# A change to a kernel

A Trainium2 kernel in raw Bass. Each change is traced through the code before it is run; then its result is given, and at the end why.

## The kernel

This version passes the check below. Parts that the changes do not touch are left out, as marked.

~~~python
from contextlib import ExitStack
import numpy as np
import concourse.bass as bass
from concourse import mybir
F32 = mybir.dt.float32
BF16 = mybir.dt.bfloat16
ALU = mybir.AluOpType
ACT = mybir.ActivationFunctionType
AX_X = mybir.AxisListType.X
P = 128
Q_PARTS = (0, 0, 1, 0, 2, 1)
K_PARTS = (0, 1, 0, 2, 0, 1)
# ... lines 13 to 18 left out
B_COLS = 640 + 8 * 128
# ... lines 20 to 36 left out
        for part in range(3):
# ... lines 38 to 42 left out
    def wait_ge(self, sem, value):
        name = sem.name
        if value > self.passed.get(name, 0):
            self.e.wait_ge(sem, value)
            self.passed[name] = value
def semaphores(nc, ctx, stage, names):
    return {n: ctx.enter_context(nc.semaphore(f"{stage}_{n}")) for n in names.split()}
class Net:
    def __init__(self, nc, ctx, B, L, D):
        self.nc, self.B, self.L, self.D = nc, B, L, D
        self.T = L // P
        sb = lambda n, s, d=F32: ctx.enter_context(nc.sbuf_tensor(n, s, d))
# ... lines 55 to 61 left out
        self.mean_var = sb("mean_var", [P, B * self.T, 2])
        self.rstd = sb("rstd", [P, B * self.T])
        self.banks = [ctx.enter_context(nc.psum_tensor(f"bank{i}", [P, 512], F32)) for i in range(8)]
        self.ident = self.cf[:, F_IDENT:F_IDENT + P]
        self.ones = self.cf[:, F_ONES:F_ONES + P]
# ... lines 67 to 81 left out
    for tt in range(2):
# ... lines 83 to 89 left out
STACK = 6 * HD
# ... lines 91 to 94 left out
    for pair in range(2):
# ... lines 96 to 101 left out
UNITS = units_of_group()
N_UNITS = len(UNITS)
# ... lines 104 to 106 left out
ATTEND = ((3,), (2,), (1, 0))
BACK_LAG = 10
TURN_SLOT = 3
S_BUFS, INV_BUFS, PROB_BUFS = 11, 3, 13
# ... lines 111 to 117 left out
def attended_by(n):
    g, u = divmod(n, N_UNITS)
    part = max(k for k, blocks in enumerate(ATTEND) for _, ib, _ in UNITS[u] if ib in blocks)
    return 3 * g + part + 1
def product(e, net, n, bank, qs, ks, rows, mask, stacks=2):
# ... lines 123 to 132 left out
def attend(e, g, part, o_bank, values_ones, prob, bufs=PROB_BUFS, stacks=2):
# ... lines 134 to 146 left out
        half, at = divmod(n, HALF_UNITS)
# ... lines 148 to 155 left out
class AttentionWeights:
    def __init__(self, net, ctx, kind, args):
        self.net, self.kind, self.args = net, kind, args
        sb = lambda n, s: ctx.enter_context(net.nc.sbuf_tensor(f"{kind}_{n}", s, F32))
        D = net.D
# ... lines 161 to 171 left out
    def load(self, q):
        a, D = self.args, self.net.D
# ... lines 174 to 190 left out
def load_start(net, ctx, x_dram, cf_dram, cb_dram, weights):
    nc = net.nc
    net.x_loaded = [ctx.enter_context(nc.semaphore(f"x{b}_loaded")) for b in range(net.B)]
    s = semaphores(nc, ctx, "start", "const_b const_f")
    with nc.sbuf_tensor("stage_b", [P, B_COLS], F32) as stage, nc.Block() as block:
# ... lines 196 to 223 left out
    g, at = divmod(n - RATIO_GROUP, N_UNITS)
    return g if at == 0 and 0 <= g < groups else None
def ratio_row_at(n, rows):
    for step, at in enumerate(RATIO_ROW):
# ... lines 228 to 243 left out
def ratio_attention(net, w):
    nc, B, L, D, T = net.nc, net.B, net.L, net.D, net.T
    halves, total = 2 * B, 2 * B * HALF_UNITS
    post = ratio_post_uses(total)
    with ExitStack() as ctx:
        s = semaphores(nc, ctx, "ratio", RATIO_SEMS)
        sb = lambda n, sh, d=F32: ctx.enter_context(nc.sbuf_tensor(f"ratio_{n}", sh, d))
        qs = sb("q_stack", [P, 2, HALF, L], BF16)
        ks = sb("k_stack", [P, 2, HALF, L], BF16)
        xnT = sb("xn_T", [P, 2, L])
        xn = sb("xn", [P, 2, D])
# ... lines 255 to 268 left out
        sq = sb("squares", [P, 2, L])
# ... lines 270 to 275 left out
        bk = net.banks
        den_bank, dot_banks, exp_banks, o_bank, prep_bank, post_bank = bk[0], bk[1:3], bk[3:5], bk[5], bk[6], bk[7]
        sides = "qk"
        gathered = lambda half: (s[f"gathered{half % 2}"], 16 * 14 * (half // 2 + 1))
        def pe(q):
            e = q.e
            def turn_x(b, pair):
                use = ratio_prep(b, f"x{pair}")
                q.wait_ge(s["xn"], 2 * b + pair + 1)
                q.wait_ge(s["prep_read"], use - 1)
                turn_blocks(e, prep_bank, lambda t: xn[:, t % 2, :], pair, net.ident).then_inc(s["prep_filled"])
# ... lines 287 to 372 left out
            for n in range(total + 2 * HALF_UNITS):
# ... lines 374 to 390 left out
                g, part = divmod(n - BACK_LAG - N_UNITS, N_UNITS)
# ... lines 392 to 396 left out
        def act(q):
            e = q.e
            def inverse_root(n):
                wd = width(UNITS[n % N_UNITS])
                to = inv[:, n % INV_BUFS, 0:wd]
# ... lines 402 to 418 left out
            def keep_x(b, pair):
                q.wait_ge(s["prep_filled"], ratio_prep(b, f"x{pair}"))
                e.activation(xnT[:, :, pair * 256:(pair + 1) * 256],
                             prep_bank[:, :].rearrange("p (c t) -> p c t", c=2), ACT.Copy).then_inc(s["prep_read"])
# ... lines 423 to 465 left out
        def dve(q):
            e = q.e
            def normal(b, pair):
                q.wait_ge(net.x_loaded[b], 16)
                q.wait_ge(s["rstd"], b + 1)
                q.wait_ge(s["bn_aggr"], b + 1)
                q.wait_ge(s["prep_filled"], ratio_prep(b, "x0") if pair else ratio_prep(b - 1, "x1") if b else 0)
                for tt in range(2):
                    t = b * T + 2 * pair + tt
                    i = e.tensor_scalar(xn[:, tt, :], net.x[:, t, :], net.mean_var[:, t, 0:1],
                                        net.rstd[:, t:t + 1], ALU.subtract, ALU.mult)
                i.then_inc(s["xn"])
# ... lines 478 to 542 left out
            def add_row(b, pair):
                xs = net.x[:, b * T + 2 * pair:b * T + 2 * pair + 2, :]
# ... lines 545 to 560 left out
            ones = lambda stack: stack[STACK:P, :, :, :].rearrange("p s h t -> p (s h t)").bitcast(F32)
# ... lines 562 to 565 left out
            for n in range(total + 2 * HALF_UNITS):
# ... lines 567 to 584 left out
                g, part = divmod(n - BACK_LAG - N_UNITS, N_UNITS)
                if 0 <= g < total // N_UNITS and part == len(ATTEND) - 1:
                    keep_group(g)
        def pool(q):
# ... lines 589 to 595 left out
            def split_maxima(pair):
                ms = pair % M_BUFS
                part = lambda k: m_parts[:, ms, 8 * k:8 * k + 8]
# ... lines 599 to 617 left out
            ones = lambda stack: stack[STACK:P, :, :, :].rearrange("p s h t -> p (s h t)").bitcast(F32)
# ... lines 619 to 704 left out
ZEROED_LAG = 18
FOLD_PROBS = 11
STACKS, FOLDS, TURNED = 3, 8, 3
# ... lines 708 to 711 left out
    g, at = divmod(n - GROUPS_FROM, N_UNITS)
    return g if at == 0 and 0 <= g < groups else None
def row_at(n, rows):
    for step, at in enumerate(ROW_STEPS):
# ... lines 716 to 726 left out
        b, at = row_at(n, total // HALF_UNITS // 2)
# ... lines 728 to 737 left out
        half, at = divmod(n, HALF_UNITS)
# ... lines 739 to 747 left out
def zeroed_attention(net, w):
    nc, B, L, D, T = net.nc, net.B, net.L, net.D, net.T
    halves, total = 2 * B, 2 * B * HALF_UNITS
    post = fold_uses(total)
    prep = zeroed_prep_uses(B)
    with ExitStack() as ctx:
        s = semaphores(nc, ctx, "zeroed", ZEROED_SEMS)
        sb = lambda n, sh, d=F32: ctx.enter_context(nc.sbuf_tensor(f"zeroed_{n}", sh, d))
        qs = sb("q_stack", [P, STACKS, HALF, L], BF16)
        ks = sb("k_stack", [P, STACKS, HALF, L], BF16)
        xnT = sb("xn_T", [P, 2, L])
        xn = sb("xn", [P, 2, D])
# ... lines 760 to 778 left out
        bk = net.banks
        dot_banks, exp_banks, o_bank, prep_bank, post_bank = bk[0:3], bk[3:5], bk[5], bk[6], bk[7]
# ... lines 781 to 784 left out
        def pe(q):
            e = q.e
            def turn_x(b, pair):
                q.wait_ge(s["xn"], 2 * b + pair + 1)
                q.wait_ge(s["prep_read"], prep["x", b, pair] - 1)
                turn_blocks(e, prep_bank, lambda t: xn[:, t % 2, :], pair, net.ident).then_inc(s["prep_filled"])
# ... lines 791 to 839 left out
            def turn_row(b, pair):
                q.wait_ge(s["o_tok"], 4 * b + 4)
                q.wait_ge(s["post_read"], post["turned", b, pair] - 1)
                turn_blocks(e, post_bank, lambda t: o_tok[:, t, :], pair, net.ident).then_inc(s["post_filled"])
# ... lines 844 to 867 left out
            for n in range(total + 4 * HALF_UNITS):
# ... lines 869 to 883 left out
                g, part = divmod(n - ZEROED_LAG - N_UNITS, N_UNITS)
                if 0 <= g < total // N_UNITS and part < len(ATTEND):
# ... lines 886 to 888 left out
                    attend(e, g, part, o_bank, values_ones, prob, FOLD_PROBS, STACKS).then_inc(s["attended"])
        def act(q):
            e = q.e
            def root(b):
                cols = slice(b * T, (b + 1) * T)
                q.wait_ge(s["bn_aggr"], b + 1)
                e.activation(net.rstd[:, cols], net.mean_var[:, cols, 1], ACT.Ln, bias=net.eps_ln[:, :]).then_inc(s["log_var"])
                q.wait_ge(s["log_var"], b + 1)
                e.activation(net.rstd[:, cols], net.rstd[:, cols], ACT.Exp, scale=-0.5).then_inc(s["rstd"])
            def keep_x(b, pair):
                q.wait_ge(s["prep_filled"], prep["x", b, pair])
                e.activation(xnT[:, :, pair * 256:(pair + 1) * 256],
                             prep_bank[:, :].rearrange("p (c t) -> p c t", c=2), ACT.Copy).then_inc(s["prep_read"])
            def split(half, side):
# ... lines 903 to 905 left out
                e.activation(parts[:, side, 0, :], prep_bank[:, :], ACT.Identity, bias=w.bias_qk[:, side:side + 1]).then_inc(s["hi"])
            def keep_suffix(half):
                q.wait_ge(s["prep_filled"], prep["s", half])
                q.wait_ge(s["masked_part"], 2 * (half - STACKS) + 2)
                e.activation(suffix[:, half % STACKS, :, :], prep_bank[:, :].rearrange("p (t d) -> p t d", t=T),
                             ACT.Copy).then_inc(s["prep_read"])
            def masked_weight(pair):
# ... lines 913 to 915 left out
                e.activation(c_masked[:, ms, :], neg[:, ms, :], ACT.Exp, scale=0.25).then_inc(s["c_masked"])
            def exponential(n):
# ... lines 918 to 921 left out
                e.activation(prob[:, n % FOLD_PROBS, 0:wd], exp_banks[n % 2][:, 0:wd], ACT.Exp, scale=0.25).then_inc(s["prob"])
# ... lines 923 to 932 left out
            def keep_group(g):
# ... lines 934 to 936 left out
                e.activation(o_group[:, :], o_bank[:, :], ACT.Copy).then_inc(s["o_group"])
            def keep_row(b, pair):
                q.wait_ge(s["post_filled"], post["turned", b, pair])
                e.activation(oT[:, :, :], post_bank[:, :].rearrange("p (c t) -> p c t", c=2), ACT.Copy).then_inc(s["post_read"])
# ... lines 941 to 958 left out
            for n in range(total + 4 * HALF_UNITS):
# ... lines 960 to 971 left out
                g, part = divmod(n - ZEROED_LAG - N_UNITS, N_UNITS)
                if 0 <= g < total // N_UNITS and part == len(ATTEND) - 1:
                    keep_group(g)
        def dve(q):
            e = q.e
            def normal(b, pair):
                q.wait_ge(s["rstd"], b + 1)
                q.wait_ge(s["bn_aggr"], b + 1)
                q.wait_ge(s["prep_filled"], prep["x", b, 0] if pair else prep["x", b - 1, 1] if b else 0)
                for tt in range(2):
                    t = b * T + 2 * pair + tt
                    i = e.tensor_scalar(xn[:, tt, :], net.x[:, t, :], net.mean_var[:, t, 0:1],
                                        net.rstd[:, t:t + 1], ALU.subtract, ALU.mult)
                i.then_inc(s["xn"])
            def split(half, side):
# ... lines 987 to 989 left out
                e.scalar_tensor_tensor(out=rest[:, :], in0=prep_bank[:, :], scalar=w.bias_qk[:, side:side + 1],
                                       in1=parts[:, side, 0, :], op0=ALU.add, op1=ALU.subtract).then_inc(s["prep_read"])
# ... lines 992 to 1012 left out
            def keep_maxima(pair):
                q.wait_ge(s["post_filled"], post["maxima", pair])
                q.wait_ge(*folded(pair - TURNED))
                e.tensor_copy(mT[:, pair % TURNED, :], post_bank[0:8 * FOLD_ROWS, 0:P // 2].bitcast(BF16)).then_inc(s["post_read"])
            def finish_group(g):
# ... lines 1018 to 1024 left out
                e.tensor_tensor(rec[:, :, :], view[:, :, :, HD], cnt, ALU.add).then_inc(s["den_sum"])
                e.tensor_tensor(sums, view[:, :, :, 0:HD], sums, ALU.add).then_inc(s["post_read"])
# ... lines 1027 to 1030 left out
                if b:
                    q.wait_ge(s["post_filled"], post["turned", b - 1, 1])
                e.tensor_tensor(out, sums, rec[:, :, :].unsqueeze(3).to_broadcast([P, T, GROUP, HD]), ALU.mult).then_inc(s["o_tok"])
            def add_row(b, pair):
                xs = net.x[:, b * T + 2 * pair:b * T + 2 * pair + 2, :]
                q.wait_ge(s["post_filled"], post["projected", b, pair])
                q.wait_ge(s["x_bias"], b + 1)
                e.tensor_tensor(xs, post_bank[:, :].rearrange("p (t d) -> p t d", t=2), xs, ALU.add).then_inc(s["post_read"])
# ... lines 1039 to 1075 left out
        def pool(q):
            e = q.e
            def split(half, side):
                q.wait_ge(s["mid"], 2 * half + side + 1)
                e.tensor_tensor(parts[:, side, 2, :], rest[:, :], parts[:, side, 1, :], ALU.subtract).then_inc(s["lo"])
            def masked_part(g):
# ... lines 1082 to 1084 left out
                for k in range(2):
# ... lines 1086 to 1089 left out
                    i = e.tensor_tensor(c_cnt[:, g % 2, :, 2 * k:2 * k + 2], c,
                                        net.cf[:, F_COUNT:F_COUNT + T].unsqueeze(2).to_broadcast([P, T, 2]), ALU.mult)
                i.then_inc(s["masked_part"])
            def split_maxima(pair):
                ms = pair % FOLDS
                part = lambda k: m_parts[:, pair % TURNED, 8 * k:8 * k + 8]
                q.wait_ge(s["maxima"], (pair + 1) * PAIR_UNITS)
                q.wait_ge(s["c_masked"], pair - FOLDS + 1)
                e.tensor_scalar(neg[:, ms, :], mx[:, ms, :], 0.0, -1.0, ALU.max, ALU.mult).then_inc(s["m_neg"])
# ... lines 1099 to 1103 left out
                e.tensor_copy(part(0), neg[:, ms, :]).then_inc(s["m_hi"])
                q.wait_ge(s["m_hi"], pair + 1)
                e.tensor_tensor(m_rest[:, :], neg[:, ms, :], part(0), ALU.subtract).then_inc(s["m_rest"])
                q.wait_ge(s["m_rest"], pair + 1)
                e.tensor_copy(part(1), m_rest[:, :]).then_inc(s["m_mid"])
                q.wait_ge(s["m_mid"], pair + 1)
                e.tensor_tensor(part(2), m_rest[:, :], part(1), ALU.subtract).then_inc(s["m_lo"])
            def prepare(half, at):
                if half + 2 < halves and at in Z_SPLIT_AT:
                    split(half + 2, Z_SPLIT_AT.index(at))
# ... lines 1114 to 1119 left out
            for n in range(total + 4 * HALF_UNITS):
# ... lines 1121 to 1127 left out
                if step == 0:
                    q.wait_ge(w.sem, w.loaded)
                    q.wait_ge(s["xn"], 2 * b + 2)
                    e.tensor_tensor(net.xb(b), net.xb(b), w.bias_o[:, :].unsqueeze(1).to_broadcast([P, T, D]),
                                    ALU.add).then_inc(s["x_bias"])
                g, part = divmod(n - ZEROED_LAG - N_UNITS, N_UNITS)
                if 0 <= g < total // N_UNITS and part == len(ATTEND) - 1:
                    masked_part(g)
        def sp(q):
            e = q.e
            def send_parts(half, side):
# ... lines 1139 to 1142 left out
                for part in range(3):
                    e.dma_start(part_dram[side][half % 2][part].rearrange("d h t -> h d t"),
                                parts[:, side, part, :]).then_inc(s[f"parts_{sides[side]}"], 16)
            def gather(half):
# ... lines 1147 to 1151 left out
                for stack, side, order in ((qs, 0, Q_PARTS), (ks, 1, K_PARTS)):
                    for strip, part in enumerate(order):
                        e.dma_start(stack[strip * HD:(strip + 1) * HD, dst, :, :],
                                    part_dram[side][st][part]).then_inc(sem, 16)
# ... lines 1156 to 1159 left out
            for n in range(total):
                half, at = divmod(n, HALF_UNITS)
                if half + 2 < halves:
                    if at in Z_SPLIT_AT:
                        send_parts(half + 2, Z_SPLIT_AT.index(at))
# ... lines 1165 to 1173 left out
            @block.vector
            def _(e):
                dve(Seq(e))
            @block.gpsimd
            def _(e):
                pool(Seq(e))
            @block.tensor
            def _(e):
                pe(Seq(e))
F = 1024
FC = F // P
# ... lines 1185 to 1196 stand in the diff
    nc, B, L, D, T = net.nc, net.B, net.L, net.D, net.T
    n_slots = B * FC
    PREP_AT = {"xa": 1, "xb": 2, "rank": 3}
    W_FIRST, TURNS = 17, 16
    def weight_step(n):
        b, f = divmod(n, FC)
        if b < B - 1:
            return 4 * b + f - 4 if f >= 4 else -1
        return 4 * (B - 1) + f if f < FC else -1
    order = [(0, "xa"), (0, "xb"), (0, "rank")]
    for n in range(n_slots):
        b, f = divmod(n, FC)
        for what, at in PREP_AT.items():
# ... lines 1210 to 1218 left out
    with ExitStack() as ctx:
        sb = lambda n, s, d=F32: ctx.enter_context(nc.sbuf_tensor(n, s, d))
        sems = semaphores(nc, ctx, "lowrank", """std scale xn prep_filled prep_read weights x_bias up gelu down
            rank_out post_filled post_read """ + TERNARY_SEMS)
        s = sems
        scale = sb("lowrank_x_scale", [P, B * T])
        xn = sb("lowrank_xn", [P, 2, D])
        xnT = sb("lowrank_xn_T", [P, 2, 2, L])
        hidden = sb("lowrank_hidden", [P, H_BUFS, L])
        u1 = sb("lowrank_u1", [P, 2, RANK])
        v1 = sb("lowrank_v1", [RANK, F])
        u2 = sb("lowrank_u2", [P, FC, RANK])
        v2 = sb("lowrank_v2_twice", [P, D])
        b1 = sb("lowrank_b1", [P, FC])
        b2 = sb("lowrank_b2", [P, D])
        rank_in = sb("lowrank_rank_in", [RANK, 2, L])
        rank_sums = sb("lowrank_rank_out", [P, 2, L])
        n_w = F * D // P
# ... lines 1237 to 1240 left out
        bk = net.banks
        h_banks, prep_bank, post_bank, down_banks = bk[0:2], bk[2], bk[3], bk[4:8]
        loaded = 16 * 7
        turns = [(0, row, col) for col in range(2) for row in range(0, 8, 2)] + [(1, 0, col) for col in range(8)]
        def pe(q):
            e = q.e
            def turn_x(b, pair):
                q.wait_ge(s["xn"], 2 * b + pair + 1)
                q.wait_ge(s["prep_read"], prep[b, ("xa", "xb")[pair]] - 1)
                turn_blocks(e, prep_bank, lambda t: xn[:, t % 2, :], pair, net.ident).then_inc(s["prep_filled"])
            def rank(b):
                q.wait_ge(s["weights"], loaded)
                q.wait_ge(s["prep_read"], prep[b, "rank"] - 1)
                for c in range(2):
                    i = e.matmul(prep_bank[0:RANK, :], u1[:, c, :], xnT[:, b % 2, c, :], start=(c == 0), stop=(c == 1))
                i.then_inc(s["prep_filled"])
            def prepare(b, f):
                if f in (1, 2):
                    turn_x(b, f - 1)
                if f == 3:
                    rank(b)
            def quantise(step):
                if step in (5, 10):
                    k = step // 10
                    q.wait_ge(s["w_abs_row"], k + 1)
                    q.wait_ge(s["prep_read"], prep["sum", k] - 1)
# ... lines 1267 to 1273 stand in the diff
                        i = e.transpose(prep_bank[:, j * P:(j + 1) * P],
                                        w_pos[:, k, (row + j) * cols + col * P:(row + j) * cols + (col + 1) * P], net.ident)
                    i.then_inc(s["prep_filled"])
            def up(n):
                b, f = divmod(n, FC)
                q.wait_ge(s["prep_read"], prep[b, "rank"])
                q.wait_ge(s["gelu"], n - 1)
                e.matmul(h_banks[n % 2][:, :], v1[:, f * P:(f + 1) * P], rank_in[:, b % 2, :],
                         start=True, stop=True).then_inc(s["up"])
            def down(n):
                b, f = divmod(n, FC)
                q.wait_ge(s["gelu"], n + 1)
                q.wait_ge(s["rank_out"], b - 3)
                for k in range(2):
                    i = e.matmul(down_banks[b % 4][k * RANK:(k + 1) * RANK, :], u2[:, f - 1 + k, :],
                                 hidden[:, (n - 1 + k) % H_BUFS, :], start=(f == 1), stop=(f == FC - 1), skip_group_check=True)
                i.then_inc(s["down"])
            def out(b, pair):
                q.wait_ge(s["rank_out"], b + 1)
                q.wait_ge(s["post_read"], post(b, pair) - 1)
                for tt in range(2):
                    t = 2 * pair + tt
                    i = e.matmul(post_bank[:, tt * D:(tt + 1) * D], rank_sums[:, b % 2, t * P:(t + 1) * P], v2[:, :],
# ... lines 1297 to 1300 left out
            for n in range(n_slots + FC):
                b, f = divmod(n, FC)
                if n < n_slots:
                    up(n)
                m = n - DOWN_LAG
                if 0 <= m < n_slots and m % 2:
                    down(m)
                if b + 1 < B:
                    prepare(b + 1, f)
                if n < n_slots:
# ... lines 1311 to 1313 left out
        def act(q):
            e = q.e
            e.activation(scale[:, :], net.mean_var[:, :, 1], ACT.Sqrt, bias=net.eps_ln[:, :]).then_inc(s["std"])
            for n in range(n_slots):
                b, f = divmod(n, FC)
                q.wait_ge(s["weights"], loaded)
                q.wait_ge(s["up"], n + 1)
                q.wait_ge(s["down"], (n - H_BUFS) // 2 + 1)
                e.activation(hidden[:, n % H_BUFS, :], h_banks[n % 2][:, :], ACT.Gelu_apprx_tanh,
                             bias=b1[:, f:f + 1]).then_inc(s["gelu"])
                step = weight_step(n) - W_FIRST
                if 0 <= step < TURNS:
                    k, row, col = turns[step]
                    q.wait_ge(s["prep_filled"], prep["turn", step])
                    dst = (ternary.up, ternary.down)[k]
                    e.activation(dst[:, col, row * P:(row + 2) * P], prep_bank[:, 0:2 * P], ACT.Copy).then_inc(s["prep_read"])
        def dve(q):
            e = q.e
            def normal(b, pair):
                q.wait_ge(s["scale"], 1)
                q.wait_ge(s["prep_filled"], prep[b, "xa"] if pair else prep[b - 1, "xb"] if b else 0)
                for tt in range(2):
                    t = b * T + 2 * pair + tt
                    i = e.tensor_scalar(xn[:, tt, :], net.x[:, t, :], net.mean_var[:, t, 0:1], scale[:, t:t + 1],
                                        ALU.subtract, ALU.mult)
                i.then_inc(s["xn"])
            def keep_x(b, pair):
                q.wait_ge(s["prep_filled"], prep[b, ("xa", "xb")[pair]])
                if b >= 2:
                    q.wait_ge(s["prep_read"], prep[b - 2, "rank"])
                e.tensor_copy(xnT[:, b % 2, :, pair * 256:(pair + 1) * 256],
                              prep_bank[:, :].rearrange("p (c t) -> p c t", c=2)).then_inc(s["prep_read"])
            def keep_rank(b):
                q.wait_ge(s["prep_filled"], prep[b, "rank"])
                q.wait_ge(s["up"], (b - 1) * FC)
                e.tensor_copy(rank_in[:, b % 2, :], prep_bank[0:RANK, :]).then_inc(s["prep_read"])
            def prepare(b, f):
                if f in (1, 2):
                    keep_x(b, f - 1)
                if f < 2:
                    normal(b, f)
                if f == 3:
                    keep_rank(b)
            def quantise(step):
                if step in (1, 3):
                    k = step // 2
                    q.wait_ge(s[("up_loaded", "down_loaded")[k]], 16)
                    e.scalar_tensor_tensor(out=w_pos[:, k, :], in0=w_loaded[:, k, :], scalar=-1.0, in1=w_loaded[:, k, :],
                                           op0=ALU.mult, op1=ALU.max).then_inc(s["w_abs"])
                if step in (2, 4):
                    k = step // 2 - 1
                    q.wait_ge(s["w_abs"], k + 1)
                    e.tensor_reduce(w_th[:, k, 0:1], w_pos[:, k, :], AX_X, ALU.add).then_inc(s["w_abs_row"])
                if step in (5, 10):
                    k = step // 10
                    q.wait_ge(s["prep_filled"], prep["sum", k])
                    e.tensor_scalar(w_th[:, k, 1:2], prep_bank[:, 0:1], 1.0 / (F * D), 0.5, ALU.mult, ALU.mult).then_inc(s["prep_read"])
                    q.wait_ge(s["prep_read"], prep["sum", k])
                    e.tensor_scalar(w_th[:, k, 2:3], w_th[:, k, 1:2], -1.0, None, ALU.mult).then_inc(s["neg_threshold"])
            def keep_sums(b):
                q.wait_ge(s["down"], 4 * b + 4)
                q.wait_ge(s["post_filled"], 2 * (b - 1))
                e.tensor_copy(rank_sums[:, b % 2, :], down_banks[b % 4][:, :]).then_inc(s["rank_out"])
            def add(b, pair):
                xs = net.x[:, b * T + 2 * pair:b * T + 2 * pair + 2, :]
                q.wait_ge(s["post_filled"], post(b, pair))
                q.wait_ge(s["x_bias"], b + 1)
                e.tensor_tensor(xs, post_bank[:, :].rearrange("p (t d) -> p t d", t=2), xs, ALU.add).then_inc(s["post_read"])
            zeroed.zero(q)
            q.wait_ge(s["std"], 1)
            e.reciprocal(scale[:, :], scale[:, :]).then_inc(s["scale"])
            for f in range(4):
                prepare(0, f)
            for n in range(n_slots + FC):
                b, f = divmod(n, FC)
                if b + 1 < B:
                    prepare(b + 1, f)
                if n < n_slots:
# ... lines 1392 to 1394 left out
                if b and f in (4, 5):
                    add(b - 1, f - 4)
        def pool(q):
            e = q.e
            def bias(b):
                q.wait_ge(s["weights"], loaded)
                q.wait_ge(s["xn"], 2 * b + 2)
                e.tensor_tensor(net.xb(b), net.xb(b), b2[:, :].unsqueeze(1).to_broadcast([P, T, D]), ALU.add).then_inc(s["x_bias"])
            def quantise(step):
                k, i = divmod(step - 5, 5)
                if k not in (0, 1):
                    return
                w, pos, neg = w_loaded[:, k, :], w_pos[:, k, :], w_neg[:, k, :]
                if i == 0:
                    q.wait_ge(s["prep_read"], prep["sum", k])
                    e.tensor_scalar(pos, w, w_th[:, k, 1:2], None, ALU.is_gt).then_inc(s["w_above"])
                    q.wait_ge(s["neg_threshold"], k + 1)
                    e.tensor_scalar(neg, w, w_th[:, k, 2:3], None, ALU.is_lt).then_inc(s["w_below"])
                if i == 2:
# ... lines 1414 to 1425 stand in the diff
                if b + 1 < B and f == 3:
                    bias(b + 1)
                quantise(weight_step(n))
        def sp(q):
            e = q.e
            e.dma_start(u1[:, :, :], args["U1"].rearrange("(c p) r -> p c r", p=P)).then_inc(s["weights"], 16)
            e.dma_start(v1[:, :], args["V1"]).then_inc(s["weights"], 16)
            e.dma_start(u2[:, :, :], args["U2"].rearrange("(f p) r -> p f r", p=P)).then_inc(s["weights"], 16)
            for k in range(2):
                e.dma_start(v2[k * RANK:(k + 1) * RANK, :], args["V2"]).then_inc(s["weights"], 16)
            e.dma_start(b1[:, :], args["b1"].rearrange("(f p) -> p f", p=P), allow_slow_non_contiguous=True).then_inc(s["weights"], 16)
            e.dma_start(b2[:, :], args["b2"].partition_broadcast(P)).then_inc(s["weights"], 16)
            for k, (name, rows) in enumerate((("w_up", 8), ("w_down", 2))):
                e.dma_start(w_loaded[:, k, :].rearrange("p (g n) -> p g n", g=rows),
                            ternary.args[name].rearrange("(g p) n -> p g n", p=P)).then_inc(s[("up_loaded", "down_loaded")[k]], 16)
            zeroed.load(q)
        with nc.Block() as block:
            @block.sync
            def _(e):
                sp(Seq(e))
            @block.scalar
            def _(e):
                act(Seq(e))
            @block.vector
            def _(e):
                dve(Seq(e))
            @block.gpsimd
            def _(e):
                pool(Seq(e))
# ... lines 1455 to 1506 stand in the diff
            turn_x(0, 1)
            for n in range(n_slots + FC):
# ... lines 1509 to 1575 stand in the diff
            q.wait_ge(s["scale"], 1)
            e.tensor_tensor(rms[:, :], rms[:, :], scale[:, :], ALU.mult).then_inc(s["rms"])
            q.wait_ge(s["rms"], 1)
            e.tensor_scalar(rms[:, :], rms[:, :], 1e-8, None, ALU.add).then_inc(s["rms"])
            q.wait_ge(s["rms"], 2)
# ... lines 1581 to 1605 stand in the diff
                        q.wait_ge(s["h_summed"], summed(n) - 1)
                    e.tensor_tensor(total[:, b % 2, :], total[:, b % 2, :], sq[:, n % 2, :], ALU.add).then_inc(s["h_summed"])
# ... lines 1608 to 1614 stand in the diff
        with nc.Block() as block:
            @block.sync
            def _(e):
                sp(Seq(e))
            @block.scalar
            def _(e):
                act(Seq(e))
            @block.vector
            def _(e):
                dve(Seq(e))
            @block.gpsimd
# ... lines 1626 to 1630 left out
def two_layer_kernel(nc, a, out):
    B, L, D = a["L0_attn_x"].shape
    with ExitStack() as ctx:
        net = Net(nc, ctx, B, L, D)
# ... lines 1635 to 1640 left out
        ternary = TernaryWeights(net, ctx, {k: a[f"L1_ffn_{k}"] for k in ("w_up", "w_down")})
        zeroed = AttentionWeights(net, ctx, "zeroed", {
            "w_in": a["L1_attn_Wqkv"], "b_in": a["L1_attn_bqkv"],
            "w_o": a["L1_attn_Wr"], "b_o": a["L1_attn_br"]})
        lowrank_feed_forward(net, {k: a[f"L0_ffn_{k}"] for k in ("U1", "V1", "b1", "U2", "V2", "b2")}, ternary, zeroed)
        zeroed_attention(net, zeroed)
        ternary_feed_forward(net, ternary, out)
# ... lines 1648 to 1664 left out
~~~

## The check

Each version is built for the chip and then run in the instruction-level simulator with its race detector on. The run must end, and the outputs must be finite and agree with the reference within bounds. A version can fail by a data race, a semaphore race, a deadlock, NaN or inf, wrong values, a read of memory that it has not written, or a refusal by the build. The simulator fills memory that was never written with NaN and refuses most reads of bytes that still belong to an earlier tile. The race detector takes semaphore waits and drains, with what follows from them, as order. Queue order serves between TensorE's matmuls and transposes, except in the row-tile case below; on another engine it does not order a compute instruction's write after an earlier compute instruction's read, whatever the distance. It also counts as data races, when nothing orders them, two engines on one PSUM bank and 32-partition quadrant, reads included; two matmuls from different row tiles of one tiling mode into one bank and quadrant; and two Pool instructions in which different Q7 cores both read or both write the same 16 partitions, the cores being counted from each operand's start partition. A wait on an engine's compute instruction covers its earlier compute instructions. Most reads of SBUF or PSUM bytes last written under another tensor's name are refused, padding included.

## Change 1, to the kernel above

~~~diff
--- before.py
+++ after.py
@@ -1185,12 +1185,11 @@
 RANK = 64
 DOWN_LAG = 2
 H_BUFS = 4
-TERNARY_SEMS = """up_loaded down_loaded w_abs w_abs_row w_abs_sum threshold neg_threshold w_above w_below w_t
-    w_t_less w_q"""
+TERNARY_SEMS = "up_loaded down_loaded w_abs w_abs_row neg_threshold w_above w_below w_t"
 class TernaryWeights:
     def __init__(self, net, ctx, args):
         self.net, self.args = net, args
-        sb = lambda n, s: ctx.enter_context(net.nc.sbuf_tensor(f"ternary_{n}", s, F32))
+        sb = lambda n, s: ctx.enter_context(net.nc.sbuf_tensor(f"ternary_{n}", s, BF16))
         self.up = sb("w_up_T", [P, 2, F])
         self.down = sb("w_down_T", [P, FC, net.D])
 def lowrank_feed_forward(net, args, ternary, zeroed):
@@ -1267,7 +1266,7 @@
                     e.matmul(prep_bank[:, 0:1], net.ones, w_th[:, k, 0:1], start=True, stop=True).then_inc(s["prep_filled"])
                 if W_FIRST <= step < W_FIRST + TURNS:
                     k, row, col = turns[step - W_FIRST]
-                    q.wait_ge(s["w_q"], k + 1)
+                    q.wait_ge(s["w_t"], k + 1)
                     q.wait_ge(s["prep_read"], prep["turn", step - W_FIRST] - 1)
                     cols = (2, 8)[k] * P
                     for j in range(2):
@@ -1414,12 +1413,6 @@
                     q.wait_ge(s["w_above"], k + 1)
                     q.wait_ge(s["w_below"], k + 1)
                     e.tensor_tensor(pos, pos, neg, ALU.subtract).then_inc(s["w_t"])
-                if i == 3:
-                    q.wait_ge(s["w_t"], k + 1)
-                    e.tensor_tensor(pos, pos, w, ALU.subtract).then_inc(s["w_t_less"])
-                if i == 4:
-                    q.wait_ge(s["w_t_less"], k + 1)
-                    e.tensor_tensor(pos, pos, w, ALU.add).then_inc(s["w_q"])
             bias(0)
             for n in range(n_slots):
                 b, f = divmod(n, FC)
@@ -1455,52 +1448,65 @@
             @block.tensor
             def _(e):
                 pe(Seq(e))
+T_LAG = 3
+H_BANKS = 3
+T_XN_AT, T_TURN_AT, T_SPLIT_AT, T_SUMS_AT, T_SCALE_AT, T_FINISH_AT = (0, 2), (1, 4), (2, 5), 5, 5, 6
 def ternary_feed_forward(net, ternary, result):
     nc, B, L, D, T = net.nc, net.B, net.L, net.D, net.T
     n_slots = B * FC
     with ExitStack() as ctx:
         sb = lambda n, s, d=F32: ctx.enter_context(nc.sbuf_tensor(f"ternary_{n}", s, d))
-        s = semaphores(nc, ctx, "ternary", """std scale rms xn turned xnT up gelu h_squared h_summed down h_rows h_rms
-            h_rms_eps h_scale x_added stored""")
+        s = semaphores(nc, ctx, "ternary", """std scale rms xn turned x_hi x_rest x_mid x_lo up gelu h_hi h_squared h_rest h_mid h_lo
+            h_summed down h_rows h_rms h_rms_eps h_scale x_added stored""")
+        added = lambda b: T * (b + 1)
         scale = sb("x_scale", [P, B * T])
         rms = sb("x_rms", [P, B * T])
         xn = sb("xn", [P, 2, D])
-        xnT = sb("xn_T", [P, 2, 2, L])
-        hidden = sb("hidden", [P, H_BUFS, L])
+        x_parts = sb("x_parts", [P, 2, 3, 2, L], BF16)
+        x_rest = sb("x_rest", [P, 2, L // 2])
+        h_parts = sb("h_parts", [P, H_BUFS, 3, L], BF16)
+        h_rest = sb("h_rest", [P, 2, L])
         sq = sb("squares", [P, 2, L])
         total = sb("square_sum", [P, 2, L])
         hs = sb("h_scale", [P, 2, T])
         bk = net.banks
-        h_banks, prep_bank, post_bank, down_banks = bk[0:2], bk[2], bk[3], bk[4:8]
+        h_banks, prep_bank, down_banks = bk[0:3], bk[3], bk[4:8]
         summed = lambda n: (n // FC) * (FC - 1) + n % FC
         def pe(q):
             e = q.e
             def turn_x(b, pair):
                 q.wait_ge(s["xn"], 2 * b + pair + 1)
-                q.wait_ge(s["xnT"], 2 * b + pair)
+                q.wait_ge(s["x_rest"], 2 * b + pair)
+                if pair == 0:
+                    q.wait_ge(s["h_rms"], b - 2)
                 turn_blocks(e, prep_bank, lambda t: xn[:, t % 2, :], pair, net.ident).then_inc(s["turned"])
             def up(n):
                 b, f = divmod(n, FC)
-                q.wait_ge(s["xnT"], 2 * b + 2)
-                q.wait_ge(s["gelu"], n - 1)
+                q.wait_ge(s["x_lo"], 2 * b + 2)
+                q.wait_ge(s["h_rest"], n - H_BANKS + 1)
                 for c in range(2):
-                    i = e.matmul(h_banks[n % 2][:, :], ternary.up[:, c, f * P:(f + 1) * P], xnT[:, b % 2, c, :],
-                                 start=(c == 0), stop=(c == 1))
+                    for part in range(3):
+                        i = e.matmul(h_banks[n % H_BANKS][:, :], ternary.up[:, c, f * P:(f + 1) * P], x_parts[:, b % 2, part, c, :],
+                                     start=(c == 0 and part == 0), stop=(c == 1 and part == 2))
                 i.then_inc(s["up"])
             def down(n):
                 b, f = divmod(n, FC)
                 banks = down_banks[2 * (b % 2):2 * (b % 2) + 2]
-                q.wait_ge(s["gelu"], n + 1)
-                q.wait_ge(s["x_added"], b - 1)
+                q.wait_ge(s["h_lo"], n + 1)
+                q.wait_ge(s["x_added"], added(b - 2) if b >= 2 else 0)
                 for t in range(T):
-                    i = e.matmul(banks[t // 2][:, (t % 2) * D:(t % 2 + 1) * D], hidden[:, n % H_BUFS, t * P:(t + 1) * P],
-                                 ternary.down[:, f, :], start=(f == 0 and t % 2 == 0), stop=(f == FC - 1), skip_group_check=True)
+                    for part in range(3):
+                        i = e.matmul(banks[t // 2][:, (t % 2) * D:(t % 2 + 1) * D],
+                                     h_parts[:, n % H_BUFS, part, t * P:(t + 1) * P], ternary.down[:, f, :],
+                                     start=(f == 0 and t % 2 == 0 and part == 0), stop=(f == FC - 1 and part == 2),
+                                     skip_group_check=True)
                 i.then_inc(s["down"])
             def row_sums(b):
                 q.wait_ge(s["h_summed"], (b + 1) * (FC - 1))
                 q.wait_ge(s["h_rms"], b)
+                q.wait_ge(s["x_rest"], min(2 * (b + 3), 2 * B))
                 for t in range(T):
-                    i = e.matmul(post_bank[:, t:t + 1], total[:, b % 2, t * P:(t + 1) * P], net.ones[:, 0:1],
+                    i = e.matmul(prep_bank[:, t:t + 1], total[:, b % 2, t * P:(t + 1) * P], net.ones[:, 0:1],
                                  start=True, stop=True)
                 i.then_inc(s["h_rows"])
             turn_x(0, 0)
@@ -1509,67 +1515,93 @@
                 b, f = divmod(n, FC)
                 if n < n_slots:
                     up(n)
-                if 0 <= n - DOWN_LAG < n_slots:
-                    down(n - DOWN_LAG)
-                if b + 1 < B and f in (1, 2):
-                    turn_x(b + 1, f - 1)
-                if b and f == 2:
+                if 0 <= n - T_LAG < n_slots:
+                    down(n - T_LAG)
+                if b + 1 < B and f in T_TURN_AT:
+                    turn_x(b + 1, T_TURN_AT.index(f))
+                if b and f == T_SUMS_AT:
                     row_sums(b - 1)
         def act(q):
             e = q.e
+            def keep_x(b, pair):
+                q.wait_ge(s["turned"], 2 * b + pair + 1)
+                q.wait_ge(s["up"], (b - 1) * FC)
+                e.activation(x_parts[:, b % 2, 0, :, pair * 256:(pair + 1) * 256],
+                             prep_bank[:, :].rearrange("p (c t) -> p c t", c=2), ACT.Copy).then_inc(s["x_hi"])
+            def gelu(n):
+                q.wait_ge(s["up"], n + 1)
+                e.activation(h_banks[n % H_BANKS][:, :], h_banks[n % H_BANKS][:, :], ACT.Gelu).then_inc(s["gelu"])
+            def high_part(n):
+                q.wait_ge(s["gelu"], n + 1)
+                q.wait_ge(s["down"], n - H_BUFS + 1)
+                e.activation(h_parts[:, n % H_BUFS, 0, :], h_banks[n % H_BANKS][:, :], ACT.Copy).then_inc(s["h_hi"])
+            def square(n):
+                b, f = divmod(n, FC)
+                to = sq[:, n % 2, :]
+                if f == 0:
+                    q.wait_ge(s["h_rows"], b - 1)
+                    to = total[:, b % 2, :]
+                else:
+                    used = n - 4 if f == 2 else n - 2
+                    if used > 0:
+                        q.wait_ge(s["h_summed"], summed(used))
+                e.activation(to, h_banks[n % H_BANKS][:, :], ACT.Square).then_inc(s["h_squared"])
             e.activation(scale[:, :], net.mean_var[:, :, 1], ACT.Sqrt, bias=net.eps_ln[:, :]).then_inc(s["std"])
             e.activation(rms[:, :], net.mean_var[:, :, 1], ACT.Sqrt).then_inc(s["std"])
+            keep_x(0, 0)
+            keep_x(0, 1)
             for n in range(n_slots + FC):
                 b, f = divmod(n, FC)
                 if n < n_slots:
-                    q.wait_ge(s["up"], n + 1)
-                    q.wait_ge(s["down"], n - H_BUFS + 1)
-                    q.wait_ge(s["h_squared"], n - H_BUFS + 1)
-                    e.activation(hidden[:, n % H_BUFS, :], h_banks[n % 2][:, :], ACT.Gelu).then_inc(s["gelu"])
-                if b and f == 3:
+                    gelu(n)
+                    high_part(n)
+                    square(n)
+                if b + 1 < B and f in T_TURN_AT:
+                    keep_x(b + 1, T_TURN_AT.index(f))
+                if b and f == T_SCALE_AT:
                     q.wait_ge(s["h_rows"], b)
-                    q.wait_ge(s["x_added"], b - 2)
-                    e.activation(hs[:, (b - 1) % 2, :], post_bank[:, 0:T], ACT.Sqrt, scale=1.0 / F).then_inc(s["h_rms"])
+                    q.wait_ge(s["x_added"], added(b - 3) if b >= 3 else 0)
+                    e.activation(hs[:, (b - 1) % 2, :], prep_bank[:, 0:T], ACT.Sqrt, scale=1.0 / F).then_inc(s["h_rms"])
         def dve(q):
             e = q.e
-            def normal(b, pair):
-                q.wait_ge(s["scale"], 2)
-                q.wait_ge(s["turned"], 2 * b + pair)
-                for tt in range(2):
-                    t = b * T + 2 * pair + tt
-                    i = e.tensor_scalar(xn[:, tt, :], net.x[:, t, :], net.mean_var[:, t, 0:1], scale[:, t:t + 1],
-                                        ALU.subtract, ALU.mult)
-                i.then_inc(s["xn"])
-            def keep_x(b, pair):
-                q.wait_ge(s["turned"], 2 * b + pair + 1)
+            def split_x(b, pair):
+                at = 2 * b + pair
+                part = lambda k: x_parts[:, b % 2, k, :, pair * 256:(pair + 1) * 256]
+                q.wait_ge(s["x_hi"], at + 1)
                 q.wait_ge(s["up"], (b - 1) * FC)
-                e.tensor_copy(xnT[:, b % 2, :, pair * 256:(pair + 1) * 256],
-                              prep_bank[:, :].rearrange("p (c t) -> p c t", c=2)).then_inc(s["xnT"])
-            def square(n):
-                b, f = divmod(n, FC)
-                h = hidden[:, n % H_BUFS, :]
-                q.wait_ge(s["gelu"], n + 1)
-                if f == 0:
-                    q.wait_ge(s["h_rows"], b - 1)
-                    e.tensor_tensor(total[:, b % 2, :], h, h, ALU.mult).then_inc(s["h_squared"])
-                    return
-                used = n - 4 if f == 2 else n - 2
-                if used > 0:
-                    q.wait_ge(s["h_summed"], summed(used))
-                e.tensor_tensor(sq[:, n % 2, :], h, h, ALU.mult).then_inc(s["h_squared"])
-            def finish(b):
+                q.wait_ge(s["x_lo"], at)
+                e.tensor_tensor(x_rest[:, :, :], prep_bank[:, :].rearrange("p (c t) -> p c t", c=2), part(0),
+                                ALU.subtract).then_inc(s["x_rest"])
+                q.wait_ge(s["x_rest"], at + 1)
+                e.tensor_copy(part(1), x_rest[:, :, :]).then_inc(s["x_mid"])
+                q.wait_ge(s["x_mid"], at + 1)
+                e.tensor_tensor(part(2), x_rest[:, :, :], part(1), ALU.subtract).then_inc(s["x_lo"])
+            def split_rest(n):
+                q.wait_ge(s["h_hi"], n + 1)
+                q.wait_ge(s["h_squared"], n + 1)
+                q.wait_ge(s["h_lo"], n - 1)
+                e.tensor_tensor(h_rest[:, n % 2, :], h_banks[n % H_BANKS][:, :], h_parts[:, n % H_BUFS, 0, :],
+                                ALU.subtract).then_inc(s["h_rest"])
+            def split_mid(n):
+                q.wait_ge(s["h_rest"], n + 1)
+                q.wait_ge(s["down"], n - H_BUFS + 1)
+                e.tensor_copy(h_parts[:, n % H_BUFS, 1, :], h_rest[:, n % 2, :]).then_inc(s["h_mid"])
+            def split_low(n):
+                q.wait_ge(s["h_mid"], n + 1)
+                e.tensor_tensor(h_parts[:, n % H_BUFS, 2, :], h_rest[:, n % 2, :], h_parts[:, n % H_BUFS, 1, :],
+                                ALU.subtract).then_inc(s["h_lo"])
+            def hidden_scale(b):
                 out = hs[:, b % 2, :]
                 q.wait_ge(s["h_rms"], b + 1)
                 e.tensor_scalar(out, out, 1e-8, None, ALU.add).then_inc(s["h_rms_eps"])
                 q.wait_ge(s["h_rms_eps"], b + 1)
                 e.reciprocal(out, out).then_inc(s["h_scale"])
+            def finish(b, t):
+                xs = net.x[:, b * T + t, :]
                 q.wait_ge(s["h_scale"], b + 1)
                 q.wait_ge(s["down"], (b + 1) * FC)
-                for t in range(T):
-                    xs = net.x[:, b * T + t, :]
-                    i = e.scalar_tensor_tensor(out=xs, in0=down_banks[2 * (b % 2) + t // 2][:, (t % 2) * D:(t % 2 + 1) * D],
-                                               scalar=hs[:, b % 2, t:t + 1], in1=xs, op0=ALU.mult, op1=ALU.add)
-                i.then_inc(s["x_added"])
+                e.scalar_tensor_tensor(out=xs, in0=down_banks[2 * (b % 2) + t // 2][:, (t % 2) * D:(t % 2 + 1) * D],
+                                       scalar=hs[:, b % 2, t:t + 1], in1=xs, op0=ALU.mult, op1=ALU.add).then_inc(s["x_added"])
             q.wait_ge(s["std"], 1)
             e.reciprocal(scale[:, :], scale[:, :]).then_inc(s["scale"])
             q.wait_ge(s["std"], 2)
@@ -1581,25 +1613,39 @@
             e.reciprocal(rms[:, :], rms[:, :]).then_inc(s["rms"])
             q.wait_ge(s["rms"], 3)
             e.tensor_tensor(scale[:, :], scale[:, :], rms[:, :], ALU.mult).then_inc(s["scale"])
-            normal(0, 0)
-            keep_x(0, 0)
-            normal(0, 1)
-            keep_x(0, 1)
-            for n in range(n_slots + FC):
+            for pair in range(2):
+                split_x(0, pair)
+            for n in range(n_slots + 2 * FC):
                 b, f = divmod(n, FC)
                 if n < n_slots:
-                    square(n)
-                if b + 1 < B:
-                    if f in (1, 2):
-                        keep_x(b + 1, f - 1)
-                    if f < 2:
-                        normal(b + 1, f)
-                if b and f == 3:
-                    finish(b - 1)
+                    split_rest(n)
+                if 0 <= n - 1 < n_slots:
+                    split_low(n - 1)
+                if n < n_slots:
+                    split_mid(n)
+                if b + 1 < B and f in T_SPLIT_AT:
+                    split_x(b + 1, T_SPLIT_AT.index(f))
+                if 0 < b <= B and f == T_SCALE_AT:
+                    hidden_scale(b - 1)
+                done, t = divmod(n - FC - T_FINISH_AT, FC)
+                if 0 <= done < B and t < T:
+                    finish(done, t)
         def pool(q):
             e = q.e
+            def normal(b, pair):
+                q.wait_ge(s["scale"], 2)
+                q.wait_ge(s["turned"], 2 * b + pair)
+                for tt in range(2):
+                    t = b * T + 2 * pair + tt
+                    i = e.tensor_scalar(xn[:, tt, :], net.x[:, t, :], net.mean_var[:, t, 0:1], scale[:, t:t + 1],
+                                        ALU.subtract, ALU.mult)
+                i.then_inc(s["xn"])
+            normal(0, 0)
+            normal(0, 1)
             for n in range(n_slots):
                 b, f = divmod(n, FC)
+                if b + 1 < B and f in T_XN_AT:
+                    normal(b + 1, T_XN_AT.index(f))
                 if f:
                     q.wait_ge(s["h_squared"], n + 1)
                     if f > 1:
@@ -1608,7 +1654,7 @@
         def sp(q):
             e = q.e
             for b in range(B):
-                q.wait_ge(s["x_added"], b + 1)
+                q.wait_ge(s["x_added"], added(b))
                 e.dma_start(result[b].rearrange("(t p) d -> p t d", p=P), net.xb(b)).then_inc(s["stored"], 16)
             q.wait_ge(s["stored"], 16 * B)
             e.nop()
~~~

### Trace

1. Hunks in order.
   - Hunk 1: `TERNARY_SEMS` shrinks. `ternary.up` and `ternary.down` become BF16.
   - Hunk 2: the lowrank PE waits on `w_t` instead of `w_q`.
   - Hunk 3: the Pool steps `i == 3` and `i == 4` go.
   - Hunk 4: new lags and three `h_banks` (0-2). `prep_bank` is bank 3 and also takes the row sums; `down_banks` are 4-7. New buffers are `x_parts`, `x_rest`, `h_parts`, `h_rest`. `up`, `down` and `row_sums` are rewritten.
   - Hunk 5: ACT gets `keep_x`, an in-place `gelu`, `high_part` and `square`. DVE gets the splits, `hidden_scale` and a `finish` per t.
   - Hunk 6: the DVE loop runs to `n_slots + 2 * FC`. Pool takes over `normal`.
   - Hunk 7: the DMA waits on `added(b)`.

2. Ternary weights. Dropped names: `w_abs_sum`, `threshold`, `w_t_less`, `w_q`. No printed line still uses them. The Pool subtraction at `i == 2` increments `w_t` once per k, at steps 7 and 12; PE waits `w_t >= k + 1` from step 17. The stored values are -1, 0, 1, exact in BF16, and ACT Copy casts them out of fp32 PSUM. The old `(t - w) + w` differs only by rounding. Closed.

3. Space, with D = 256 and L = 512. In the ternary stage, `xnT` and `hidden` free 16 KiB. The new buffers take 12 + 2 + 12 + 4 = 30 KiB, and the weights save 8 KiB. Net growth there is 6 KiB, in a stage holding about 40 KiB of its own buffers. The lowrank and zeroed attention stages lose 8 KiB. The full total cannot be formed, and growth is small.

4. Operand legality. Both matmul operands in `up` and `down` are BF16 with fp32 PSUM output. `row_sums` keeps fp32 on both sides. `split_rest` and `split_x` each read one PSUM input and one SBUF input, within the Trainium skill's PSUM limit of one tensor input for VectorE. The in-place `gelu` writes fp32 to PSUM, a 4-byte write. Pool `normal` touches SBUF only. Legal.

5. Can `up(n)` overwrite a bank still in use? Bank n%3 was last used by n-3. The wait is `h_rest >= n - 2`, so `split_rest(n-3)` is done, and it had waited `h_hi` and `h_squared` at n-2. For n = 3 the wait is 1 and reuses bank 0 after all ACT and DVE accesses. `gelu(n)` waits `up >= n+1`; `high_part` waits `gelu >= n+1`; `square` follows under that passed wait. ACT and DVE never read the bank together, since `split_rest(n)` waits `h_squared >= n+1`. Closed.

6. `h_parts`, four slots. `high_part(n)` waits `down >= n-3`, so `down(n-4)` is complete; at n = 4 that is 1. That `down` waited `h_lo >= n-3`, which covers the DVE reads of part 0. `split_mid` has the same `down` wait, and `split_low` follows it through `h_mid`. `down(n)` waits `h_lo >= n+1`, which carries `h_mid`, `h_rest` and `h_hi`. Closed.

7. `h_rest`, two slots. `split_rest(n)` waits `h_lo >= n-1`, so `split_low(n-2)` is done, and that one had waited for `split_mid(n-2)`. DVE order in slot n is rest(n), low(n-1), mid(n), so the awaited value comes from slot n-1. Low(n_slots-1) runs in slot n_slots. Closed.

8. `x_parts` and `x_rest`. `keep_x(2, 0)` waits `up >= 8`, all of batch 0, and buffer 0 is then free. `up` waits `x_lo >= 2b+2`, covering three parts and both pairs. `split_x` waits `x_lo >= at` before rewriting `x_rest`. Closed.

9. Bank 3, now shared. The PE sequence in block b is `turn_x(b+1,0)` at f=1, `turn_x(b+1,1)` at f=4, `row_sums(b-1)` at f=5.
   - Does `turn_x(b',0)` overwrite sums not yet read? The previous sums are `row_sums(b'-3)`, whose ACT read makes `h_rms` b'-2. The wait is `b - 2` with b = b'. It matches.
   - Each turn waits `x_rest >= 2b+pair`, and that DVE read waited `x_hi`, so both readers of the previous turn are done.
   - `row_sums(r)` waits `x_rest >= 2(r+3)`. With r = b-1 this is 2(b+2), exactly the pair turned at f=4. The cap 2B serves the last blocks.
   - ACT Sqrt waits `h_rows`, by when DVE has left the bank.
   No collision remains.

10. Down banks. `start` is set only for f=0, t even, part 0. By the Trainium skill's PSUM page it clears the bits of the whole 2 KiB bank; t odd in the same bank then overwrites at part 0 and accumulates afterwards. Clearing for t=0 precedes any t=1 write, and t=2 uses the other bank. Batch b waits `x_added >= 4(b-1)`, that is `finish(b-2, 3)`. `finish(b)` waits `down >= 8(b+1)`. Closed.

11. Squares. At f=0 the output is `total[b%2]`, with `h_rows >= b-1` covering `row_sums(b-2)`. At f=1, n-2 is (b-1,7) in `sq[1]`; at f=2, slot n-2 never used `sq`, so n-4 is (b-1,6); from f=3 it is n-2. `summed(17) = 2*7+1 = 15`, matching seven Pool adds per batch. The Pool add waits `h_squared` and the previous sum. Closed.

12. `hs` and x. ACT rewrites `hs[(b-1)%2]` after `added(b-3) = 4(b-2)`, which is `finish(b-3,3)`. `finish` waits `h_scale`. Its write of x follows Pool's read through xn, turned, x parts, up and down. The DMA waits for 4(b+1). Pool's `xn` rewrite waits `turned >= 2b+pair`.

13. Deadlock at block b, f=5: PE issues `up`, `down`, then `row_sums`, waiting for `split_x(b+1,1)` in DVE slot 5. That needs `x_hi` from ACT slot 4 and `h_squared` of slot 5, which needs `up` already issued. ACT Sqrt follows `square` and waits for PE; DVE `hidden_scale` follows `split_x`. No cycle. At f=4, PE waits for DVE slot 2, which needs ACT slot 1. Pool's `normal(b+1,1)` at f=2 needs PE slot 1, whose `xn` came from Pool slot 0. `down(b,0)` at PE slot (b,3) waits for `finish(b-2,3)` in DVE slot (b,1). At start, `turn_x(0,1)` needs `split_x(0,0)`, which needs `keep_x(0,0)`; both precede the loops.

14. Tail. `row_sums(B-1)` is at n = 8B+5 < 8B+8. The last `finish` is at n = 8B+9 < 8B+16. The last `down` is at 8B+2. All counts are reached.

15. Values. Three BF16 parts of gelu and of x keep close to fp32 precision against exact weights. No fault was found. The riskiest new access is `row_sums` in bank 3, closed by `q.wait_ge(s["x_rest"], min(2 * (b + 3), 2 * B))` with `q.wait_ge(s["h_rms"], b - 2)` on the other side. The forecast is a pass.

Verdict before the run: it passes the check (chance of passing: 90 in 100).

### Result

The version passed the check. It also gave the right result on a Trainium2 chip.

## Why change 1 passed

A near version deadlocked:

~~~text
DeadlockException: Deadlock detected!
simulate(): machine quiescent with 44 timeline(s) still parked — deadlock:
  core 0 I-51648: parked on SemWait { wait: SyncWait { sync_type: semaphore, id: 252, ant_name: Some("ternary_x_added"), wait_mode: sem_ge_imm, wait_value: Some(4), wait_reg: None }, receive_overhead_ns: 0 }
  core 0 I-51756: parked on SemWait { wait: SyncWait { sync_type: semaphore, id: 234, ant_name: Some("ternary_turned"), wait_mode: sem_ge_imm, wait_value: Some(5), wait_reg: None }, receive_overhead_ns: 8 }
[cut]
~~~

From that version to this one:

~~~diff
--- before.py
+++ after.py
@@ -1479,5 +1479,5 @@
                 q.wait_ge(s["x_rest"], 2 * b + pair)
                 if pair == 0:
-                    q.wait_ge(s["h_rms"], b - 1)
+                    q.wait_ge(s["h_rms"], b - 2)
                 turn_blocks(e, prep_bank, lambda t: xn[:, t % 2, :], pair, net.ident).then_inc(s["turned"])
             def up(n):
@@ -1505,5 +1505,5 @@
                 q.wait_ge(s["h_summed"], (b + 1) * (FC - 1))
                 q.wait_ge(s["h_rms"], b)
-                q.wait_ge(s["x_rest"], min(2 * (b + 2), 2 * B))
+                q.wait_ge(s["x_rest"], min(2 * (b + 3), 2 * B))
                 for t in range(T):
                     i = e.matmul(prep_bank[:, t:t + 1], total[:, b % 2, t * P:(t + 1) * P], net.ones[:, 0:1],
~~~

The riskiest place is bank 3, which the x turns and the row sums now share, so each must wait for the other's readers. On PE, `turn_x(b', 0)` is issued in block b'-1 at f = 1 and `row_sums(b-1)` in block b at f = 5. The last sums issued before `turn_x(b', 0)` are therefore `row_sums(b'-3)`, and their ACT read brings `h_rms` to b'-2. `q.wait_ge(s["h_rms"], b - 2)` asks for exactly that.

The near version asked for b - 1. At `turn_x(2, 0)` it needed `h_rms` 1, which comes from `row_sums(0)`, queued later on the same PE in block 1. PE stopped with `turned` at 4. The message fits: the wait for `ternary_turned` 5 is that of ACT's `keep_x(2, 0)` or of Pool's `normal(2, 1)`, which both ask for 5, and `ternary_x_added` 4 is likely SP waiting for batch 0, since `added(0)` is 4.

The other changed line guards the opposite side. When `row_sums(b)` is issued, 2(b+3) pairs have been turned. The new wait covers them all. With the near version's 2(b+2), `turn_x(b+2, 1)`, issued just before on PE, has already waited for `x_rest` 2b+5, so only the last pair's reads would be unordered against the sums, a race not run there. The counting rule comes from the code: an in-order queue cannot wait for a result of its own later instruction.

The trace in hindsight. The forecast was right. Step 9 decided it: it counted `h_rms` b'-2 and `x_rest` 2(b+2) with r = b-1, and both recount correctly. Step 13 tested f = 4 and f = 5 for cycles but not the `h_rms` wait at f = 1, where the near version hung; step 9 had matched that count, though only as an overwrite question. Step 3 left the space total open, and the accepted build settles it. Its sizes took D = 256 and L = 512, whose values are not printed. The matching outputs also settle step 15's precision estimate for the check's inputs.

To carry over. When two uses of one PSUM bank are interleaved on a single PE queue, count for each wait which producer has already been issued ahead of it: one count too high deadlocks, one too low leaves a reader unordered unless another wait already covers it.
